# A change to a kernel

A Trainium2 kernel in raw Bass. Each change is traced through the code before it is run; then its result is given, and at the end why.

## The inputs

The reference program's inputs, by name, type and shape:

~~~text
x: float32 [4, 512, 512]
ctx_1024: float32 [4, 512, 256]
L0_xattn_Wq: float32 [128, 256]
L0_xattn_bq: float32 [128]
L0_xattn_Wk: float32 [128, 256]
L0_xattn_bk: float32 [128]
L0_ffn_w1: float32 [2048, 512]
L0_ffn_b1: float32 [2048]
L0_ffn_w2: float32 [512, 2048]
L0_ffn_b2: float32 [512]
~~~

## The kernel

This version passes the check below. Parts that the changes do not touch are left out, as marked.

~~~python
from contextlib import ExitStack
import concourse.bass as bass
from concourse import mybir
from concourse.alu_op_type import AluOpType as ALU
ACT = mybir.ActivationFunctionType
AX = mybir.AxisListType
F32 = mybir.dt.float32
F16 = mybir.dt.float16
U8 = mybir.dt.uint8
I32 = mybir.dt.int32
LN_SCALE = 2.0 ** 10
PROB_SCALE = 2.0 ** 15
HIDDEN_TOP = 2.0 ** 14
LN_EPS = 1e-5
QUANT_EPS = 1e-8
WARM_UP = 10
WARM_UP_2 = 4
ROUND = 1.5 * 2.0 ** 23
def xattn_ffn(nc, x, ctx_in, Wq, bq, Wk, bk, w1, b1, w2, b2, out):
    B, L, D = x.shape
    C = ctx_in.shape[2]
    H = Wq.shape[0]
    F = w1.shape[0]
    P = 128
    NT = L // P
    NC = C // P
    ND = D // P
    NF = F // P
    Q = 4
    R = P // Q
    NCH = 8
    WN = F * D // P
    CH = WN // NCH
    GROUPS = NF // 4
    EARLY = 2
    LAST = B - 1
    B1, W1, W2 = 0, 1, 2
    assert ctx_in.shape[1] == L and D == L and H == P and D == ND * P and B == 4
    with ExitStack() as stack:
        def sb(name, shape, dt=F32):
            return stack.enter_context(nc.sbuf_tensor(name, shape, dt))
        def sem(name):
            return stack.enter_context(nc.semaphore(name))
        x_sb = sb("x_sb", [P, B, NT, D])
        w1_raw = sb("w1_raw", [P, NF, D])
        w2_raw = sb("w2_raw", [P, ND, F])
        w1T = sb("w1T", [P, NF, ND, P], F16)
        x2T = sb("x2T", [P, 2, 2, 2, ND, L // 2], F16)
        gT_hi = sb("gT_hi", [P, NF, L], F16)
        gT_lo = sb("gT_lo", [P, NF, L], F16)
        xn = sb("xn", [P, NT, D])
        probs = sb("probs", [P, NT, D])
        x2n = sb("x2n", [P, NT, D])
        W_raw = x2n[:, 0:2, 0:C]
        W_columns = W_raw.rearrange("p s (i k) -> p s k i", k=NC)
        ctx_sb = sb("ctx_sb", [P, L // R, C // Q])
        ctxT = sb("ctxT", [P, NC, L])
        qkT = sb("qkT", [P, 2, L])
        WT = sb("WT", [P, 2, NC, H])
        abs_out = sb("abs_out", [P, CH], U8)
        b2_sb = sb("b2_sb", [P, D])
        ident = sb("ident", [P, P])
        ones = sb("ones", [P, P])
        b1_rows = ones[0:NF]
        b1_col = sb("b1_col", [P, NF])
        b1_abs = sb("b1_abs", [P, NF])
        bqk = sb("bqk", [P, 2])
        bound = sb("bound", [P, 1])
        h_scale = sb("h_scale", [P, 1])
# ... lines 70 to 91 left out
        ST = 2 * NT * D
# ... lines 93 to 96 left out
        N_TERNARY = 4
        def x2_stage(b):
            return lo_stage[:, 0] if b == 0 else w1_stage[:, b % 2]
        def xn_stage(b):
            return w2_stage[:, 0]
        def probs_stage(b):
            return w2_stage[:, 1]
        def stage_tile(stage, v, t):
            return stage[:, v].rearrange("p (j t m) -> p t j m", j=ND, t=NT)[:, t]
        def x2_stage_tile(b, v, t):
            return x2_stage(b)[:, v].rearrange("p (h j t m) -> p h t j m", h=2, j=ND, t=NT // 2)[:, t // 2, t % 2]
        def by_blocks(tile):
            return tile.rearrange("p (j m) -> p j m", j=ND)
        turned = [w1T[:].rearrange("p k j f -> p (k j f)"), gT_hi[:].rearrange("p k t -> p (k t)"),
                  w2_flat.bitcast(F16)[:, 2 * ST:4 * ST]]
        def turned_half(b, n):
            return turned[min(b, EARLY)][:, n * ST:(n + 1) * ST].rearrange("p (v j t) -> p v j t", v=2, j=ND)
        def xnT(b):
            return turned_half(b, 0)
        def probsT(b):
            return turned_half(b, 1)
        ps_t = [stack.enter_context(nc.psum_tensor(f"ps_t{i}", [P, L], F32)) for i in range(4)]
        ps_e = [stack.enter_context(nc.psum_tensor(f"ps_e{i}", [P, L], F32)) for i in range(4)]
        W_here, b1_here, bqk_here, ctx_here = sem("W_here"), sem("b1_here"), sem("bqk_here"), sem("ctx_here")
        x_here = [sem(f"x_here{b}") for b in range(B)]
        w_here = [[sem(f"w{m + 1}_here{h}") for h in range(2)] for m in range(2)]
        b2_here, out_done = sem("b2_here"), sem("out_done")
        w1T_here = [sem(f"w1T_here{c}") for c in range(NCH)]
        w2T_here = [sem(f"w2T_here{c}") for c in range(NCH)]
        x2T_here = [sem(f"x2T_here{b}") for b in range(B)]
        xnT_here = [sem(f"xnT_here{b}") for b in range(EARLY, B)]
        probsT_here = [sem(f"probsT_here{b}") for b in range(EARLY, B)]
        ident_zero, ident_done = sem("ident_zero"), sem("ident_done")
        rstd_done, xn_done = sem("rstd_done"), sem("xn_done")
        rstd2_done, x2n_done = sem("rstd2_done"), sem("x2n_done")
        scaled, rounded = sem("scaled"), sem("rounded")
        probs_done, b2_added = sem("probs_done"), sem("b2_added")
        WT_ready, b1T_ready, total_ready = sem("WT_ready"), sem("b1T_ready"), sem("total_ready")
        qk_ready, scores_ready = sem("qk_ready"), sem("scores_ready")
        xnT_ready, probsT_ready, attn_ready = sem("xnT_ready"), sem("probsT_ready"), sem("attn_ready")
        hidden_ready, y_ready = sem("hidden_ready"), sem("y_ready")
        WT_done, qkT_done, exp_done, abs_done = sem("WT_done"), sem("qkT_done"), sem("exp_done"), sem("abs_done")
        probsT_hi_done, xnT_hi_done = sem("probsT_hi_done"), sem("xnT_hi_done")
        x2_hi_done, xn_hi_done, probs_hi_done = sem("x2_hi_done"), sem("xn_hi_done"), sem("probs_hi_done")
        gelu_done, gT_hi_done = sem("gelu_done"), sem("gT_hi_done")
        zeros_done, ones_done = sem("zeros_done"), sem("ones_done")
        ln_step, ln2_step, minus_half_done = sem("ln_step"), sem("ln2_step"), sem("minus_half_done")
        xn0_read = sem("xn0_read")
        ctxT_ready, b1_col_done, b1_abs_done = sem("ctxT_ready"), sem("b1_col_done"), sem("b1_abs_done")
        stats_done, mv_done = sem("stats_done"), sem("mv_done")
        stats2_done, mv2_done = sem("stats2_done"), sem("mv2_done")
        max_done, inv_done, x2_done, y_done = sem("max_done"), sem("inv_done"), sem("x2_done"), sem("y_done")
        abs_row_done, total_read, inv_scale_done = sem("abs_row_done"), sem("total_read"), sem("inv_scale_done")
        tern_done = sem("tern_done")
        bound_step, h_scale_done = sem("bound_step"), sem("h_scale_done")
        x2_lo_done, xn_lo_done, probs_lo_done = sem("x2_lo_done"), sem("xn_lo_done"), sem("probs_lo_done")
        bank_read = [sem(f"bank_read{j}") for j in range(4)]
        N_PROBS0, N_XN1, N_PROBS1 = 0, 1, 2
        def n_hidden(b, g):
            return 3 + GROUPS * b + g
        def xn_bank(b, j):
            return ps_e[j] if b == 0 else ps_t[j]
        def qk_bank(b, s):
            return ps_t[s] if b in (1, EARLY) else ps_e[s]
        def scores_bank(b, t):
            return ps_e[t] if b <= EARLY else ps_e[t % 2]
        def chunk_source(m, c):
            if m == 0:
                return w1_flat[:, c * CH:(c + 1) * CH]
            return w2_raw[:, :, 2 * P * c:2 * P * (c + 1)]
        def chunk_whole(m, c):
            src = chunk_source(m, c)
            if m == 0:
                return src.bitcast(F16)[:, 0:CH]
            return src.bitcast(F16)[:, :, 0:2 * P]
        HALVES = (slice(0, D // 2), slice(D // 2, D))
        LAST_BANKS = (ps_e[3], ps_e[0])
        def y_bank(b, t):
            return ps_e[t] if b == 0 else ps_e[2 + t % 2]
        def attn_bank(b, t):
            return ps_e[t] if b < EARLY else ps_e[t % 2]
        x_tiles = x.rearrange("b (t p) d -> b p t d", p=P)
        ctx_view = ctx_in.rearrange("b (tb r) (q c) -> b q r tb c", r=R, q=Q)
        out_tiles = out.rearrange("b (t p) d -> b p t d", p=P)
        w_views = [w1.rearrange("(k p) d -> p k d", p=P), w2.rearrange("(j p) f -> p j f", p=P)]
        b1_view = b1.rearrange("(k c) -> k c", k=NF)
        raws = [w1_raw, w2_raw]
        block = stack.enter_context(nc.Block())
        @block.sync
        def _(sp):
            def load_ctx(b):
                if b:
                    sp.wait_ge(ctxT_ready, b)
                for q in range(Q):
                    sp.dma_start(ctx_sb[q * R:(q + 1) * R], ctx_view[b, q]).then_inc(ctx_here, 16)
            def load_x(b):
                sp.dma_start(x_sb[:, b], x_tiles[b]).then_inc(x_here[b], 16)
            def load_w(m, h):
                n = raws[m].shape[1] // 4
                for i in (2 * h, 2 * h + 1):
                    sp.dma_start(raws[m][:, i * n:(i + 1) * n, :], w_views[m][:, i * n:(i + 1) * n, :]).then_inc(w_here[m][h], 16)
            def turn(dst, stage, v, here):
                sp.dma_start_transpose(dst[:, v].rearrange("p j (t k) -> p (j t) k", t=NT), stage[:, v]).then_inc(here, 16)
            def turn_x2(b):
                if b >= 2:
                    sp.wait_ge(hidden_ready, NF * (b - 1))
                for v, done in enumerate((x2_hi_done, x2_lo_done)):
                    sp.wait_ge(done, NT * (b + 1))
                    sp.dma_start_transpose(x2T[:, b % 2, v].rearrange("p h j (t k) -> p (h j t) k", k=P),
                                           x2_stage(b)[:, v]).then_inc(x2T_here[b], 16)
            def turn_first_x2(h):
                for v, done in enumerate((x2_hi_done, x2_lo_done)):
                    sp.wait_ge(done, NT // 2 * (h + 1))
                    sp.dma_start_transpose(x2T[:, 0, v, h].rearrange("p j (t k) -> p (j t) k", k=P),
                                           x2_stage(0)[:, v, h * NT * D // 2:(h + 1) * NT * D // 2]).then_inc(x2T_here[0], 16)
            def turn_xn(b):
                if b > EARLY:
                    sp.wait_ge(attn_ready, NT * b)
                sp.wait_ge(xn_hi_done, NT * (b - EARLY + 1))
                turn(xnT(b), xn_stage(b), 0, xnT_here[b - EARLY])
                sp.wait_ge(xn_lo_done, NT * (b - EARLY + 1))
                turn(xnT(b), xn_stage(b), 1, xnT_here[b - EARLY])
            def turn_probs(b):
                sp.wait_ge(probs_hi_done, NT * (b - EARLY + 1))
                turn(probsT(b), probs_stage(b), 0, probsT_here[b - EARLY])
                sp.wait_ge(probs_lo_done, NT * (b - EARLY + 1))
                turn(probsT(b), probs_stage(b), 1, probsT_here[b - EARLY])
            def turn_w1(c):
                sp.wait_ge(tern_done, c + 1)
                sp.dma_start_transpose(w1T[:, 2 * c:2 * c + 2].rearrange("p k j f -> p (k j) f"),
                                       chunk_whole(0, c)).then_inc(w1T_here[c], 16)
            def turn_w2(c):
                if c == 0:
                    for n in range(NCH // 2):
                        sp.wait_ge(w1T_here[n], 16)
                sp.wait_ge(tern_done, NCH + c + 1)
                sp.dma_start_transpose(w2T[:, 2 * c:2 * c + 2].rearrange("p k (j e) -> p (k j) e", j=ND),
                                       w2_ternary[:, c % N_TERNARY]).then_inc(w2T_here[c], 16)
            def store(b, tiles=range(NT)):
                for t in tiles:
                    sp.wait_ge(y_done, NT * b + t + 1)
                    sp.dma_start(out_tiles[b, :, t], x_sb[:, b, t]).then_inc(out_done, 16)
            load_ctx(0)
            load_x(0)
            sp.dma_start(bqk[:, 0:1], bq.rearrange("(p a) -> p a", a=1)).then_inc(bqk_here, 16)
            sp.dma_start(bqk[:, 1:2], bk.rearrange("(p a) -> p a", a=1)).then_inc(bqk_here, 16)
            load_ctx(1)
            load_x(1)
            load_w(0, 0)
            load_w(0, 1)
            load_w(1, 0)
            load_w(1, 1)
            load_ctx(2)
            sp.dma_start(b2_sb[:], b2.rearrange("(a d) -> a d", a=1).to_broadcast([P, D])).then_inc(b2_here, 16)
            load_x(2)
            load_x(3)
            turn_first_x2(0)
            turn_w1(0)
            turn_first_x2(1)
# ... lines 256 to 271 left out
            for n, columns in enumerate(HALVES):
                sp.wait_ge(y_done, NT * B + n)
                sp.dma_start(out_tiles[LAST, :, NT - 1, columns], x_sb[:, LAST, NT - 1, columns]).then_inc(out_done, 16)
            sp.wait_ge(out_done, 16 * (B * NT + 1))
        @block.gpsimd
        def _(pool):
            def inverse_std(c, ve, r, step, n, done):
                pool.wait_ge(step, 2 * n + 2)
                nc.gpsimd.tensor_tensor(r[:, c], ve[:, c], minus_half[:, c], ALU.pow).then_inc(done, 1)
                pool.wait_ge(done, n + 1)
            def layernorm(b):
                inverse_std(slice(0, NT), var_eps, rstd, ln_step, b, rstd_done)
                if 0 < b <= EARLY:
                    pool.wait_ge(xnT_ready, ND * b)
                elif b > EARLY:
                    pool.wait_ge(xn_hi_done, NT * (b - EARLY))
                    pool.wait_ge(xn_lo_done, NT * (b - EARLY))
                for t in range(NT):
                    nc.gpsimd.tensor_scalar(xn[:, t], x_sb[:, b, t], neg_mean[:, t:t + 1], rstd[:, t:t + 1],
                                            ALU.add, ALU.mult).then_inc(xn_done, 1)
            def layernorm2(b, tiles=range(NT), step=None):
                inverse_std(slice(tiles[0], tiles[-1] + 1), var_eps2, rstd2, ln2_step, b + 1 if step is None else step,
                            rstd2_done)
                if b:
                    pool.wait_ge(x2_hi_done, NT * b)
                    pool.wait_ge(x2_lo_done, NT * b)
                else:
                    pool.wait_ge(WT_ready, 1)
                for t in tiles:
                    nc.gpsimd.tensor_scalar(x2n[:, t], x_sb[:, b, t], neg_mean2[:, t:t + 1], rstd2[:, t:t + 1],
                                            ALU.add, ALU.mult).then_inc(x2n_done, 1)
            def normalise_probs(b):
                for t in range(NT):
                    pool.wait_ge(inv_done, NT * b + t + 1)
                    nc.gpsimd.tensor_scalar(probs[:, t], probs[:, t], row_inv[:, t:t + 1], PROB_SCALE,
                                            ALU.mult, ALU.mult).then_inc(probs_done, 1)
            def add_b2(b):
                if b == 0:
                    pool.wait_ge(b2_here, 16)
                for t in range(NT):
                    pool.wait_ge(x2n_done, NT * b + t + 1)
                    nc.gpsimd.tensor_tensor(x_sb[:, b, t], x_sb[:, b, t], b2_sb[:], ALU.add).then_inc(b2_added, 1)
            def round_weights(m):
                pool.wait_ge(inv_scale_done, m + 1)
                for c in range(NCH):
                    src = chunk_source(m, c)
                    nc.gpsimd.tensor_scalar(src, src, inv_scale[:, m:m + 1], ROUND, ALU.mult,
                                            ALU.add).then_inc(scaled, 1)
                    pool.wait_ge(scaled, NCH * m + c + 1)
                    nc.gpsimd.tensor_scalar(chunk_whole(m, c), src, -ROUND, 1.0, ALU.add,
                                            ALU.mult).then_inc(rounded, 1)
            nc.gpsimd.memset(ident[:], 0.0).then_inc(ident_zero, 1)
            pool.wait_ge(ident_zero, 1)
            nc.gpsimd.affine_select(out=ident[:], in_=ident[:], compare_op=ALU.not_equal, fill=1.0, base=0,
# ... lines 326 to 336 left out
            layernorm2(1)
            layernorm(2)
            normalise_probs(2)
            add_b2(1)
            layernorm2(2)
            layernorm(3)
            normalise_probs(3)
            add_b2(2)
            layernorm2(3)
            add_b2(3)
        @block.tensor
        def _(pe):
            def warm_up(times):
                for _ in range(times):
                    nc.tensor.matmul(ps_e[0][:], gT_lo[:, 0, 0:P], gT_lo[:, 0], start=True, stop=True)
            def project(b, free):
                pe.wait_ge(ctxT_ready, b + 1)
                for s in range(2):
                    free(s)
                    for k in range(NC):
                        mm = nc.tensor.matmul(qk_bank(b, s)[:], WT[:, s, k], ctxT[:, k], start=(k == 0),
                                              stop=(k == NC - 1))
                    mm.then_inc(qk_ready, 1)
            def scores(b, tiles, free):
                pe.wait_ge(qkT_done, 2 * b + 2)
                for t in tiles:
                    free(t)
                    nc.tensor.matmul(scores_bank(b, t)[:], qkT[:, 0, t * P:(t + 1) * P], qkT[:, 1], start=True,
                                     stop=True).then_inc(scores_ready, 1)
            def turn_xn(b):
                pe.wait_ge(xn_done, NT * b + NT)
                for j in range(ND):
                    if b:
                        pe.wait_ge(bank_read[j], N_XN1)
                    else:
                        pe.wait_ge(exp_done, j + 1)
                    for t in range(NT):
                        mm = nc.tensor.transpose(xn_bank(b, j)[:, t * P:(t + 1) * P], xn[:, t, j * P:(j + 1) * P], ident[:])
                    mm.then_inc(xnT_ready, 1)
            def turn_probs(b):
                pe.wait_ge(probs_done, NT * b + NT)
                for j in range(NT):
                    if b:
                        pe.wait_ge(bank_read[j], N_PROBS1)
                    elif j < 2:
                        pe.wait_ge(qkT_done, 2 + j + 1)
                    elif j == 3:
                        pe.wait_ge(total_read, B1 + 1)
                    for t in range(NT):
                        mm = nc.tensor.transpose(ps_t[j][:, t * P:(t + 1) * P], probs[:, t, j * P:(j + 1) * P], ident[:])
                    mm.then_inc(probsT_ready, 1)
            def total(m, bank):
                pe.wait_ge(ones_done, 1)
                pe.wait_ge(abs_row_done, m + 1)
                nc.tensor.matmul(bank[:, 0:1], ones[:], abs_row[:, m:m + 1], start=True, stop=True).then_inc(total_ready, 1)
            def attend(b, free, tiles):
                for t in tiles:
                    free(t)
                    for n, (u, v) in enumerate(((0, 0), (1, 0), (0, 1))):
                        for j in range(NT):
                            if t == 0 and b < EARLY:
# ... lines 398 to 405 left out
                                if n == 2:
                                    pe.wait_ge(bank_read[j], (N_PROBS1 if b else N_PROBS0) + 1)
                            if t == 0 and b >= EARLY and n == 0 and j == 0:
                                pe.wait_ge(xnT_here[b - EARLY], 32)
                                pe.wait_ge(probsT_here[b - EARLY], 32)
                            mm = nc.tensor.matmul(attn_bank(b, t)[:], xnT(b)[:, u, j, t * P:(t + 1) * P],
                                                  probsT(b)[:, v, j], start=(n == 0 and j == 0),
                                                  stop=(n == 2 and j == NT - 1))
                    mm.then_inc(attn_ready, 1)
            def hidden(b, g):
                if g == 0:
                    pe.wait_ge(x2T_here[b], 32 if b else 64)
                for t in range(4):
                    if b == 0 and t % 2 == 0:
# ... lines 420 to 424 left out
                    for v in range(2):
                        for j in range(ND):
                            mm = nc.tensor.matmul(ps_t[t][:], w1T[:, k, j], x2T[:, b % 2, v, :, j],
                                                  start=(v == 0 and j == 0), stop=(v == 1 and j == ND - 1))
                    mm.then_inc(hidden_ready, 1)
            def first_output():
                for k in range(NF):
# ... lines 432 to 434 left out
                    for t in range(NT):
                        if k == 0:
                            pe.wait_ge(exp_done, NT * EARLY + t + 1)
                        for part in (gT_hi, gT_lo):
                            mm = nc.tensor.matmul(y_bank(0, t)[:], part[:, k, t * P:(t + 1) * P], w2T[:, k],
                                                  start=(k == 0 and part is gT_hi), stop=(k == NF - 1 and part is gT_lo))
                        if k == NF - 1:
                            mm.then_inc(y_ready, 1)
            def output(b, t):
                pe.wait_ge(y_done, NT * b + t - 1)
                for k in range(NF):
                    if t == 0:
                        pe.wait_ge(bank_read[k % 4], n_hidden(b, k // 4) + 1)
                    for part in (gT_hi, gT_lo):
                        mm = nc.tensor.matmul(y_bank(b, t)[:], part[:, k, t * P:(t + 1) * P], w2T[:, k],
                                              start=(k == 0 and part is gT_hi), stop=(k == NF - 1 and part is gT_lo))
                mm.then_inc(y_ready, 1)
            def last_output(half, columns):
                for k in range(NF):
                    for part in (gT_hi, gT_lo):
                        mm = nc.tensor.matmul(LAST_BANKS[half][:, columns], part[:, k, (NT - 1) * P:NT * P],
                                              w2T[:, k, columns], start=(k == 0 and part is gT_hi),
                                              stop=(k == NF - 1 and part is gT_lo))
                mm.then_inc(y_ready, 1)
            pe.wait_ge(zeros_done, 1)
            warm_up(WARM_UP)
            pe.wait_ge(ident_done, 1)
            pe.wait_ge(W_here, 16 * 2)
            for s in range(2):
                for k in range(NC):
                    mm = nc.tensor.transpose(ps_e[2][:, (2 * s + k) * P:(2 * s + k + 1) * P],
                                             W_columns[:, s, k], ident[:])
            mm.then_inc(WT_ready, 1)
            pe.wait_ge(b1_here, 16)
            nc.tensor.transpose(ps_e[3][:, 0:NF], b1_rows[:], ident[0:NF, 0:NF]).then_inc(b1T_ready, 1)
            warm_up(WARM_UP_2)
            pe.wait_ge(WT_done, 1)
            project(0, lambda s: None)
            total(B1, ps_t[3])
            def free(t):
                if t == 3:
                    pe.wait_ge(b1_col_done, 1)
            scores(0, range(NT), free)
            project(1, lambda k: None)
            turn_xn(0)
            turn_probs(0)
            scores(1, range(NT), lambda t: pe.wait_ge(xn0_read, t + 1))
            turn_xn(1)
            attend(0, lambda t: pe.wait_ge(exp_done, NT + t + 1), [0, 1])
            turn_probs(1)
            attend(0, lambda t: pe.wait_ge(exp_done, NT + t + 1), [2, 3])
            pe.wait_ge(bank_read[3], N_PROBS1 + 1)
            total(W1, ps_t[3])
            attend(1, lambda t: pe.wait_ge(x2_done, t + 1), range(3))
            project(2, lambda s: pe.wait_ge(bank_read[s], N_PROBS1 + 1))
            attend(1, lambda t: pe.wait_ge(x2_done, t + 1), [3])
            pe.wait_ge(total_read, W1 + 1)
            total(W2, ps_t[3])
            scores(2, range(NT), lambda t: pe.wait_ge(x2_done, NT + t + 1))
            def scores_free(b):
                def free(t):
                    if t >= 2:
                        pe.wait_ge(exp_done, NT * b + t - 1)
                return free
            def attend_free(b):
                def free(t):
                    if b == EARLY and t < 2:
                        pe.wait_ge(y_done, t + 1)
                    elif t < 2:
                        pe.wait_ge(exp_done, NT * b + t + 3)
                    else:
                        pe.wait_ge(x2_done, NT * b + t - 1)
                return free
# ... lines 508 to 510 left out
            for b in (1, 2):
# ... lines 512 to 519 left out
                if b == 1:
                    project(3, lambda s: pe.wait_ge(x2_done, NT * 2 + s + 3))
                    output(b, 0)
                    scores(3, (0, 1), scores_free(3))
# ... lines 524 to 530 left out
            for g in range(GROUPS):
                hidden(LAST, g)
            for t in range(NT - 1):
                output(LAST, t)
            for half, columns in enumerate(HALVES):
                if half == 0:
                    pe.wait_ge(y_done, NT * LAST + 2)
                else:
                    pe.wait_ge(x2_done, NT * B)
                last_output(half, columns)
        @block.scalar
        def _(act):
            def copy_qk(b):
                for s in range(2):
                    act.wait_ge(qk_ready, 2 * b + s + 1)
                    nc.scalar.activation(qkT[:, s], qk_bank(b, s)[:], ACT.Identity,
                                         bias=bqk[:, s:s + 1]).then_inc(qkT_done, 1)
            def exps(b, tiles=range(NT)):
                for t in tiles:
                    act.wait_ge(max_done, NT * b + t + 1)
                    nc.scalar.activation(probs[:, t], scores_bank(b, t)[:], ACT.Exp, bias=row_max[:, t:t + 1],
                                         accum_out=row_sum[:, t:t + 1]).then_inc(exp_done, 1)
            def high_turned_probs(b):
                for j in range(NT):
                    act.wait_ge(probsT_ready, NT * b + j + 1)
                    nc.scalar.copy(probsT(b)[:, 0, j], ps_t[j][:]).then_inc(probsT_hi_done, 1)
            def high_turned_xn(b):
                for j in range(ND):
                    act.wait_ge(xnT_ready, ND * b + j + 1)
                    nc.scalar.copy(xnT(b)[:, 0, j], xn_bank(b, j)[:]).then_inc(xnT_hi_done, 1)
            def high_x2(b, tiles=range(NT)):
                if b == 1:
                    act.wait_ge(w1T_here[6], 16)
                    act.wait_ge(w1T_here[7], 16)
                elif b == 2:
                    for n in range(N_TERNARY):
                        act.wait_ge(w2T_here[NCH - 1 - n], 16)
                elif b == 3:
                    act.wait_ge(x2T_here[1], 32)
                for t in tiles:
                    act.wait_ge(x2n_done, NT * b + t + 1)
                    nc.scalar.copy(x2_stage_tile(b, 0, t), by_blocks(x2n[:, t])).then_inc(x2_hi_done, 1)
            def high_xn(b):
                if b == EARLY:
                    act.wait_ge(tern_done, 2 * NCH)
                else:
                    act.wait_ge(xnT_here[0], 32)
                    act.wait_ge(probsT_here[0], 32)
                for t in range(NT):
                    act.wait_ge(xn_done, NT * b + t + 1)
                    nc.scalar.copy(stage_tile(xn_stage(b), 0, t), by_blocks(xn[:, t])).then_inc(xn_hi_done, 1)
            def high_probs(b):
                for t in range(NT):
                    act.wait_ge(probs_done, NT * b + t + 1)
                    nc.scalar.copy(stage_tile(probs_stage(b), 0, t), by_blocks(probs[:, t])).then_inc(probs_hi_done, 1)
            def sum_abs(m, chunks):
                flat = raws[m][:].rearrange("p a b -> p (a b)")
                for c in chunks:
                    if c % (NCH // 2) == 0:
                        act.wait_ge(w_here[m][c // (NCH // 2)], 16 * 2)
                    if m or c:
                        act.wait_ge(abs_done, NCH * m + c)
                    nc.scalar.activation(abs_out[:], flat[:, c * CH:(c + 1) * CH], ACT.Abs,
                                         accum_out=abs_sum[:, m, c:c + 1]).then_inc(abs_done, 1)
            def gelus(b, g):
                for pair in range(2):
                    for t in (2 * pair, 2 * pair + 1):
                        k = 4 * g + t
                        act.wait_ge(hidden_ready, NF * b + k + 1)
                        nc.scalar.activation(ps_t[t][:], ps_t[t][:], ACT.Gelu, scale=1.0 / LN_SCALE,
                                             bias=b1_col[:, k:k + 1]).then_inc(gelu_done, 1)
                    for t in (2 * pair, 2 * pair + 1):
                        k = 4 * g + t
                        act.wait_ge(gelu_done, NF * b + k + 1)
                        nc.scalar.activation(gT_hi[:, k], ps_t[t][:], ACT.Identity,
                                             scale=h_scale[:, 0:1]).then_inc(gT_hi_done, 1)
            act.dma_start(W_raw[:, 0, :], Wq).then_inc(W_here, 16)
            act.dma_start(W_raw[:, 1, :], Wk).then_inc(W_here, 16)
            act.dma_start(b1_rows[:], b1_view).then_inc(b1_here, 16)
            act.wait_ge(WT_ready, 1)
            nc.scalar.copy(WT[:].rearrange("p s k h -> p (s k h)"), ps_e[2][:]).then_inc(WT_done, 1)
            act.wait_ge(bqk_here, 16 * 2)
            copy_qk(0)
            exps(0)
            copy_qk(1)
            high_turned_xn(0)
            high_turned_probs(0)
            sum_abs(0, (0, 1))
            exps(1)
            high_turned_xn(1)
            sum_abs(0, (2, 3, 4, 5))
            high_turned_probs(1)
            sum_abs(0, (6, 7))
            high_x2(0, (0, 1))
            sum_abs(1, (0, 1, 2))
# ... lines 626 to 629 left out
            exps(2)
            act.wait_ge(h_scale_done, 1)
            for g in range(GROUPS):
                gelus(0, g)
# ... lines 634 to 639 left out
            high_x2(2)
            exps(3, (0, 1))
            high_xn(3)
            exps(3, (2, 3))
            high_probs(3)
            for g in range(GROUPS):
                gelus(2, g)
            high_x2(3)
            for g in range(GROUPS):
                gelus(3, g)
        @block.vector
        def _(dve):
            def turn_ctx(b):
                dve.wait_ge(ctx_here, 16 * Q * (b + 1))
                if b:
                    dve.wait_ge(qk_ready, 2 * b)
                nc.vector.transpose(ctxT[:].rearrange("p k (tb r) -> p tb k r", r=R),
                                    ctx_sb[:].rearrange("p tb (c k) -> p tb k c", c=R)).then_inc(ctxT_ready, 1)
            def low_turned_probs(b, tiles=range(NT)):
                for j in tiles:
                    dve.wait_ge(probsT_hi_done, NT * b + j + 1)
                    nc.vector.tensor_tensor(probsT(b)[:, 1, j], ps_t[j][:], probsT(b)[:, 0, j],
                                            ALU.subtract).then_inc(bank_read[j], 1)
            def low_turned_xn(b):
                for j in range(ND):
                    dve.wait_ge(xnT_hi_done, ND * b + j + 1)
                    nc.vector.tensor_tensor(xnT(b)[:, 1, j], xn_bank(b, j)[:], xnT(b)[:, 0, j],
                                            ALU.subtract).then_inc(bank_read[j] if b else xn0_read, 1)
            def low_x2(b, tiles=range(NT)):
                if b == 3:
                    dve.wait_ge(x2T_here[1], 32)
                for t in tiles:
                    dve.wait_ge(x2_hi_done, NT * b + t + 1)
                    nc.vector.tensor_tensor(x2_stage_tile(b, 1, t), by_blocks(x2n[:, t]),
                                            x2_stage_tile(b, 0, t), ALU.subtract).then_inc(x2_lo_done, 1)
            def low_xn(b):
                if b > EARLY:
                    dve.wait_ge(xnT_here[0], 32)
                    dve.wait_ge(probsT_here[0], 32)
                for t in range(NT):
                    dve.wait_ge(xn_hi_done, NT * (b - EARLY) + t + 1)
                    nc.vector.tensor_tensor(stage_tile(xn_stage(b), 1, t), by_blocks(xn[:, t]),
                                            stage_tile(xn_stage(b), 0, t), ALU.subtract).then_inc(xn_lo_done, 1)
            def low_probs(b):
                for t in range(NT):
                    dve.wait_ge(probs_hi_done, NT * (b - EARLY) + t + 1)
                    nc.vector.tensor_tensor(stage_tile(probs_stage(b), 1, t), by_blocks(probs[:, t]),
                                            stage_tile(probs_stage(b), 0, t), ALU.subtract).then_inc(probs_lo_done, 1)
            def maximum(b, t):
                dve.wait_ge(scores_ready, NT * b + t + 1)
                nc.vector.tensor_reduce(row_max[:, t:t + 1], scores_bank(b, t)[:], AX.X, ALU.max,
                                        negate=True).then_inc(max_done, 1)
            def inverse(b, t):
                dve.wait_ge(exp_done, NT * b + t + 1)
                nc.vector.reciprocal(row_inv[:, t:t + 1], row_sum[:, t:t + 1]).then_inc(inv_done, 1)
            def scaled_moments(c, mv_t, ve, nm, step):
                nc.vector.tensor_scalar(ve[:, c], mv_t[:, c, 1], LN_EPS, LN_SCALE ** -2, ALU.add, ALU.mult).then_inc(step, 1)
                nc.vector.tensor_scalar(nm[:, c], mv_t[:, c, 0], -1.0, None, ALU.mult).then_inc(step, 1)
            def moments(b):
                dve.wait_ge(x_here[b], 16)
                for t in range(NT):
                    nc.vector.bn_stats(stats[:, t], x_sb[:, b, t]).then_inc(stats_done, 1)
                for t in range(NT):
                    dve.wait_ge(stats_done, NT * b + t + 1)
                    nc.vector.bn_aggr(mv[:, t], stats[:, t]).then_inc(mv_done, 1)
                if b:
                    dve.wait_ge(xn_done, NT * b)
                dve.wait_ge(mv_done, NT * (b + 1))
                scaled_moments(slice(0, NT), mv, var_eps, neg_mean, ln_step)
            def residual(b, t):
                dve.wait_ge(attn_ready, NT * b + t + 1)
                nc.vector.scalar_tensor_tensor(out=x_sb[:, b, t], in0=attn_bank(b, t)[:],
                                               scalar=1.0 / (LN_SCALE * PROB_SCALE), in1=x_sb[:, b, t],
                                               op0=ALU.mult, op1=ALU.add).then_inc(x2_done, 1)
            def moments2(b, t):
                dve.wait_ge(x2_done, NT * b + t + 1)
                nc.vector.bn_stats(stats2[:, t], x_sb[:, b, t]).then_inc(stats2_done, 1)
            def aggregate2(b, tiles=range(NT)):
                for t in tiles:
                    dve.wait_ge(stats2_done, NT * b + t + 1)
                    nc.vector.bn_aggr(mv2[:, t], stats2[:, t]).then_inc(mv2_done, 1)
                c = slice(tiles[0], tiles[-1] + 1)
                if b:
                    dve.wait_ge(x2n_done, NT * b)
                dve.wait_ge(mv2_done, NT * b + c.stop)
                scaled_moments(c, mv2, var_eps2, neg_mean2, ln2_step)
            def abs_rows(m):
                dve.wait_ge(abs_done, NCH * m)
                nc.vector.tensor_reduce(abs_row[:, m:m + 1], abs_sum[:, m - 1], AX.X, ALU.add).then_inc(abs_row_done, 1)
            def quantiser_scale(m, bank):
                dve.wait_ge(total_ready, m + 1)
                nc.vector.tensor_scalar(scale[:, m - 1:m], bank[:, 0:1], 1.0 / (F * D), QUANT_EPS,
                                        ALU.mult, ALU.max).then_inc(total_read, 1)
                dve.wait_ge(total_read, m + 1)
                nc.vector.reciprocal(inv_scale[:, m - 1:m], scale[:, m - 1:m]).then_inc(inv_scale_done, 1)
            def b1_columns():
                dve.wait_ge(b1T_ready, 1)
                nc.vector.tensor_copy(b1_col[:], ps_e[3][:, 0:NF]).then_inc(b1_col_done, 1)
                nc.vector.memset(ones[:], 1.0).then_inc(ones_done, 1)
                dve.wait_ge(b1_col_done, 1)
                nc.vector.tensor_scalar(b1_abs[:].bitcast(I32), b1_col[:].bitcast(I32), 0x7FFFFFFF, None,
                                        ALU.bitwise_and).then_inc(b1_abs_done, 1)
                dve.wait_ge(b1_abs_done, 1)
                nc.vector.tensor_reduce(abs_row[:, B1:B1 + 1], b1_abs[:], AX.X, ALU.add).then_inc(abs_row_done, 1)
            def scale_gelu():
                dve.wait_ge(total_ready, B1 + 1)
                nc.vector.tensor_scalar(bound[:], ps_t[3][:, 0:1], float(D + 1), None, ALU.add).then_inc(total_read, 1)
                dve.wait_ge(total_read, B1 + 1)
                nc.vector.tensor_scalar(bound[:].bitcast(I32), bound[:].bitcast(I32), 0x7F800000, None,
                                        ALU.bitwise_and).then_inc(bound_step, 1)
                dve.wait_ge(bound_step, 1)
                nc.vector.tensor_scalar(h_unscale[:], bound[:], 1.0 / HIDDEN_TOP, None, ALU.mult).then_inc(bound_step, 1)
                dve.wait_ge(bound_step, 2)
                nc.vector.reciprocal(h_scale[:], h_unscale[:]).then_inc(h_scale_done, 1)
# ... lines 754 to 768 left out
            def low_gelus(b, tiles):
                for k in tiles:
                    t = k % 4
                    dve.wait_ge(gT_hi_done, NF * b + k + 1)
                    nc.vector.scalar_tensor_tensor(out=gT_lo[:, k], in0=ps_t[t][:], scalar=h_scale[:, 0:1],
                                                   in1=gT_hi[:, k], op0=ALU.mult, op1=ALU.subtract).then_inc(bank_read[t], 1)
            def result(b, t):
                dve.wait_ge(y_ready, NT * b + t + 1)
                dve.wait_ge(b2_added, NT * b + t + 1)
                nc.vector.scalar_tensor_tensor(out=x_sb[:, b, t], in0=y_bank(b, t)[:],
                                               scalar=h_unscale[:, 0:1], in1=x_sb[:, b, t],
                                               op0=ALU.mult, op1=ALU.add).then_inc(y_done, 1)
            nc.vector.memset(gT_lo[:, 0], 0.0).then_inc(zeros_done, 1)
            nc.vector.memset(minus_half[:], -0.5).then_inc(minus_half_done, 1)
            turn_ctx(0)
            b1_columns()
            moments(0)
            turn_ctx(1)
            scale_gelu()
            maximum(0, 0)
            maximum(0, 1)
            maximum(0, 2)
            inverse(0, 0)
            maximum(0, 3)
            for t in range(1, NT):
                inverse(0, t)
            moments(1)
# ... lines 796 to 925 left out
_INS = ["x", "ctx_1024", "L0_xattn_Wq", "L0_xattn_bq", "L0_xattn_Wk", "L0_xattn_bk",
        "L0_ffn_w1", "L0_ffn_b1", "L0_ffn_w2", "L0_ffn_b2"]
def kernel(**inputs):
# ... lines 929 to 933 left out
    for name in _INS:
        a = np.ascontiguousarray(inputs[name])
        arrays[f"in_{name}"] = a
        args.append(nc.dram_tensor(f"in_{name}", a.shape, mybir.dt.from_np(a.dtype), kind="ExternalInput").ap())
    shape = arrays["in_x"].shape
    out = nc.dram_tensor("out", shape, F32, kind="ExternalOutput").ap()
# ... lines 940 to 943 left out
~~~

## The check

Each version is built for the chip and then run in the instruction-level simulator with its race detector on. The run must end, and the outputs must be finite and agree with the reference within bounds. A version can fail by a data race, a semaphore race, a deadlock, NaN or inf, wrong values, a read of memory that it has not written, or a refusal by the build. The simulator fills memory that was never written with NaN and refuses most reads of bytes that still belong to an earlier tile.

## Change 1, to the kernel above

~~~diff
--- before.py
+++ after.py
@@ -14,7 +14,6 @@
 LN_EPS = 1e-5
 QUANT_EPS = 1e-8
 WARM_UP = 10
-WARM_UP_2 = 4
 ROUND = 1.5 * 2.0 ** 23
 def xattn_ffn(nc, x, ctx_in, Wq, bq, Wk, bk, w1, b1, w2, b2, out):
     B, L, D = x.shape
@@ -54,6 +53,8 @@
         W_raw = x2n[:, 0:2, 0:C]
         W_columns = W_raw.rearrange("p s (i k) -> p s k i", k=NC)
         ctx_sb = sb("ctx_sb", [P, L // R, C // Q])
+        ctx0_rows = ctx_sb[:].rearrange("p a b -> p (a b)").rearrange("p (t c) -> p t c", t=NT)
+        ctx0_columns = ctx0_rows.rearrange("p t (i k) -> p t k i", k=NC)
         ctxT = sb("ctxT", [P, NC, L])
         qkT = sb("qkT", [P, 2, L])
         WT = sb("WT", [P, 2, NC, H])
@@ -118,6 +119,7 @@
         ps_t = [stack.enter_context(nc.psum_tensor(f"ps_t{i}", [P, L], F32)) for i in range(4)]
         ps_e = [stack.enter_context(nc.psum_tensor(f"ps_e{i}", [P, L], F32)) for i in range(4)]
         W_here, b1_here, bqk_here, ctx_here = sem("W_here"), sem("b1_here"), sem("bqk_here"), sem("ctx_here")
+        ctx0_here = [sem(f"ctx0_here{h}") for h in range(2)]
         x_here = [sem(f"x_here{b}") for b in range(B)]
         w_here = [[sem(f"w{m + 1}_here{h}") for h in range(2)] for m in range(2)]
         b2_here, out_done = sem("b2_here"), sem("out_done")
@@ -132,6 +134,7 @@
         scaled, rounded = sem("scaled"), sem("rounded")
         probs_done, b2_added = sem("probs_done"), sem("b2_added")
         WT_ready, b1T_ready, total_ready = sem("WT_ready"), sem("b1T_ready"), sem("total_ready")
+        ctx0T_ready = sem("ctx0T_ready")
         qk_ready, scores_ready = sem("qk_ready"), sem("scores_ready")
         xnT_ready, probsT_ready, attn_ready = sem("xnT_ready"), sem("probsT_ready"), sem("attn_ready")
         hidden_ready, y_ready = sem("hidden_ready"), sem("y_ready")
@@ -142,6 +145,7 @@
         zeros_done, ones_done = sem("zeros_done"), sem("ones_done")
         ln_step, ln2_step, minus_half_done = sem("ln_step"), sem("ln2_step"), sem("minus_half_done")
         xn0_read = sem("xn0_read")
+        ctx0T_done = sem("ctx0T_done")
         ctxT_ready, b1_col_done, b1_abs_done = sem("ctxT_ready"), sem("b1_col_done"), sem("b1_abs_done")
         stats_done, mv_done = sem("stats_done"), sem("mv_done")
         stats2_done, mv2_done = sem("stats2_done"), sem("mv2_done")
@@ -157,7 +161,9 @@
         def xn_bank(b, j):
             return ps_e[j] if b == 0 else ps_t[j]
         def qk_bank(b, s):
-            return ps_t[s] if b in (1, EARLY) else ps_e[s]
+            if b == 0:
+                return ps_t[2 + s]
+            return ps_t[s] if b <= EARLY else ps_e[s]
         def scores_bank(b, t):
             return ps_e[t] if b <= EARLY else ps_e[t % 2]
         def chunk_source(m, c):
@@ -184,9 +190,12 @@
         block = stack.enter_context(nc.Block())
         @block.sync
         def _(sp):
+            def load_ctx0():
+                rows = ctx_in[0].rearrange("(t p) c -> p t c", p=P)
+                for h in range(2):
+                    sp.dma_start(ctx0_rows[:, 2 * h:2 * h + 2], rows[:, 2 * h:2 * h + 2]).then_inc(ctx0_here[h], 16)
             def load_ctx(b):
-                if b:
-                    sp.wait_ge(ctxT_ready, b)
+                sp.wait_ge(ctxT_ready, b)
                 for q in range(Q):
                     sp.dma_start(ctx_sb[q * R:(q + 1) * R], ctx_view[b, q]).then_inc(ctx_here, 16)
             def load_x(b):
@@ -236,10 +245,10 @@
                 for t in tiles:
                     sp.wait_ge(y_done, NT * b + t + 1)
                     sp.dma_start(out_tiles[b, :, t], x_sb[:, b, t]).then_inc(out_done, 16)
-            load_ctx(0)
-            load_x(0)
+            load_ctx0()
             sp.dma_start(bqk[:, 0:1], bq.rearrange("(p a) -> p a", a=1)).then_inc(bqk_here, 16)
             sp.dma_start(bqk[:, 1:2], bk.rearrange("(p a) -> p a", a=1)).then_inc(bqk_here, 16)
+            load_x(0)
             load_ctx(1)
             load_x(1)
             load_w(0, 0)
@@ -346,9 +355,22 @@
             add_b2(3)
         @block.tensor
         def _(pe):
-            def warm_up(times):
-                for _ in range(times):
-                    nc.tensor.matmul(ps_e[0][:], gT_lo[:, 0, 0:P], gT_lo[:, 0], start=True, stop=True)
+            def first_projection():
+                for h in range(2):
+                    pe.wait_ge(ctx0_here[h], 16)
+                    for k in range(NC):
+                        for t in (2 * h, 2 * h + 1):
+                            mm = nc.tensor.transpose(ps_t[k][:, t * P:(t + 1) * P], ctx0_columns[:, t, k], ident[:])
+                        if h == 1:
+                            mm.then_inc(ctx0T_ready, 1)
+                pe.wait_ge(WT_done, 1)
+                pe.wait_ge(ctx0T_done, 1)
+                for s in (1, 0):
+                    nc.tensor.matmul(qk_bank(0, s)[:], WT[:, s, 0], ctxT[:, 0], start=True, stop=False)
+                pe.wait_ge(ctxT_ready, 1)
+                for s in (1, 0):
+                    nc.tensor.matmul(qk_bank(0, s)[:], WT[:, s, 1], ctxT[:, 1], start=False,
+                                     stop=True).then_inc(qk_ready, 1)
             def project(b, free):
                 pe.wait_ge(ctxT_ready, b + 1)
                 for s in range(2):
@@ -358,7 +380,7 @@
                                               stop=(k == NC - 1))
                     mm.then_inc(qk_ready, 1)
             def scores(b, tiles, free):
-                pe.wait_ge(qkT_done, 2 * b + 2)
+                pe.wait_ge(qkT_done, 2 * b + 3 if b else 2)
                 for t in tiles:
                     free(t)
                     nc.tensor.matmul(scores_bank(b, t)[:], qkT[:, 0, t * P:(t + 1) * P], qkT[:, 1], start=True,
@@ -379,7 +401,7 @@
                     if b:
                         pe.wait_ge(bank_read[j], N_PROBS1)
                     elif j < 2:
-                        pe.wait_ge(qkT_done, 2 + j + 1)
+                        pe.wait_ge(qkT_done, 3 + j + 1)
                     elif j == 3:
                         pe.wait_ge(total_read, B1 + 1)
                     for t in range(NT):
@@ -457,7 +479,8 @@
                                               stop=(k == NF - 1 and part is gT_lo))
                 mm.then_inc(y_ready, 1)
             pe.wait_ge(zeros_done, 1)
-            warm_up(WARM_UP)
+            for _ in range(WARM_UP):
+                nc.tensor.matmul(ps_e[0][:], gT_lo[:, 0, 0:P], gT_lo[:, 0], start=True, stop=True)
             pe.wait_ge(ident_done, 1)
             pe.wait_ge(W_here, 16 * 2)
             for s in range(2):
@@ -465,16 +488,16 @@
                     mm = nc.tensor.transpose(ps_e[2][:, (2 * s + k) * P:(2 * s + k + 1) * P],
                                              W_columns[:, s, k], ident[:])
             mm.then_inc(WT_ready, 1)
+            first_projection()
             pe.wait_ge(b1_here, 16)
             nc.tensor.transpose(ps_e[3][:, 0:NF], b1_rows[:], ident[0:NF, 0:NF]).then_inc(b1T_ready, 1)
-            warm_up(WARM_UP_2)
-            pe.wait_ge(WT_done, 1)
-            project(0, lambda s: None)
-            total(B1, ps_t[3])
             def free(t):
-                if t == 3:
+                if t == 1:
+                    pe.wait_ge(qkT_done, 3)
+                elif t == 3:
                     pe.wait_ge(b1_col_done, 1)
             scores(0, range(NT), free)
+            total(B1, ps_t[3])
             project(1, lambda k: None)
             turn_xn(0)
             turn_probs(0)
@@ -540,6 +563,11 @@
                 last_output(half, columns)
         @block.scalar
         def _(act):
+            def copy_first_qk():
+                for s, columns, n in ((1, slice(0, L), 1), (0, slice(0, P), 2), (0, slice(P, L), 2)):
+                    act.wait_ge(qk_ready, n)
+                    nc.scalar.activation(qkT[:, s, columns], qk_bank(0, s)[:, columns], ACT.Identity,
+                                         bias=bqk[:, s:s + 1]).then_inc(qkT_done, 1)
             def copy_qk(b):
                 for s in range(2):
                     act.wait_ge(qk_ready, 2 * b + s + 1)
@@ -610,7 +638,7 @@
             act.wait_ge(WT_ready, 1)
             nc.scalar.copy(WT[:].rearrange("p s k h -> p (s k h)"), ps_e[2][:]).then_inc(WT_done, 1)
             act.wait_ge(bqk_here, 16 * 2)
-            copy_qk(0)
+            copy_first_qk()
             exps(0)
             copy_qk(1)
             high_turned_xn(0)
@@ -649,10 +677,13 @@
                 gelus(3, g)
         @block.vector
         def _(dve):
+            def copy_turned_ctx0():
+                for k, done in enumerate((ctx0T_done, ctxT_ready)):
+                    dve.wait_ge(ctx0T_ready, k + 1)
+                    nc.vector.tensor_copy(ctxT[:, k], ps_t[k][:]).then_inc(done, 1)
             def turn_ctx(b):
-                dve.wait_ge(ctx_here, 16 * Q * (b + 1))
-                if b:
-                    dve.wait_ge(qk_ready, 2 * b)
+                dve.wait_ge(ctx_here, 16 * Q * b)
+                dve.wait_ge(qk_ready, 2 * b)
                 nc.vector.transpose(ctxT[:].rearrange("p k (tb r) -> p tb k r", r=R),
                                     ctx_sb[:].rearrange("p tb (c k) -> p tb k c", c=R)).then_inc(ctxT_ready, 1)
             def low_turned_probs(b, tiles=range(NT)):
@@ -780,7 +811,7 @@
                                                op0=ALU.mult, op1=ALU.add).then_inc(y_done, 1)
             nc.vector.memset(gT_lo[:, 0], 0.0).then_inc(zeros_done, 1)
             nc.vector.memset(minus_half[:], -0.5).then_inc(minus_half_done, 1)
-            turn_ctx(0)
+            copy_turned_ctx0()
             b1_columns()
             moments(0)
             turn_ctx(1)
~~~

### Trace

**1. The hunks in order.**
- `WARM_UP_2` goes.
- `ctx0_rows` and `ctx0_columns` are new views of `ctx_sb`.
- New semaphores: `ctx0_here[0..1]`, `ctx0T_ready`, `ctx0T_done`.
- `qk_bank(0, s)` moves from `ps_e[s]` to `ps_t[2 + s]`.
- SP: `load_ctx0` loads in two DMAs, `load_ctx` always waits, and `load_x(0)` comes after the bqk loads.
- PE: `first_projection` transposes ctx 0 into `ps_t[0]`/`ps_t[1]` and projects into `ps_t[3]`/`ps_t[2]`.
- PE: `scores` and `turn_probs` shift their `qkT_done` counts. The second warm-up goes, and `total(B1, ps_t[3])` follows `scores(0)`.
- ACT: `copy_first_qk` increments `qkT_done` three times.
- DVE: `copy_turned_ctx0` replaces `turn_ctx(0)`, and `turn_ctx` waits for `16 * Q * b`.

**2. Shapes and the channel order.** `(2 * s + k) * P` must fill the 512 columns of `ps_e[2]`, so NC=2 and C=256; L=512, NT=4. `ctx_sb` holds 16*64=1024 elements per partition, and `ctx0_rows` needs 4*256=1024. Does the new layout give the old `ctxT`? Old: partition q*32+c received channel q*64+2c+k, which is 2i+k with i=q*32+c. New: `"p t (i k) -> p t k i"` takes channel 2i+k to partition i after the transpose, and column t*128+p is token t*128+p, as in `rows`. `W_columns` uses the same (i k) split, so the contraction pairs up. Batches 1 to 3 keep the old path and land in the same order.

**3. Operands.** The transposes read fp32 SBUF with an 8-byte step and write fp32 PSUM, as the `W_columns` ones do. `tensor_copy` reads one PSUM tensor and writes SBUF fp32, which is legal on VectorE. The new ACT copies read PSUM slices `0:128` and `128:512` and write `qkT`. Both DMAs keep the partition in dim 0 on the SBUF side.

**4. The ctx 0 transposes.** At h=0, after `ctx0_here[0]` ≥ 16, tiles 0 and 1 go to both banks. At h=1, k=0 writes tiles 2 and 3 and raises `ctx0T_ready` to 1, then k=1 raises it to 2. Can DVE read a bank that PE still writes? It reads `ps_t[0]` at 1, when PE has only `ps_t[1]` left to write, and `ps_t[1]` at 2. The Trainium skill's tensor engine page says matmuls complete in program order, so the increment on the last one covers the earlier ones. Repeated start flags clear only the written-bits, and nothing accumulates in these two banks. No collision follows.

**5. The projection.** `ctx0T_done` ≥ 1 covers `ctxT[:, 0]`; `ctxT_ready` ≥ 1 covers `ctxT[:, 1]`; `WT_done` covers WT. Two groups are open at once, one in `ps_t[3]` and one in `ps_t[2]`. Does the second start clear the first's bits? The PSUM page of the Trainium skill limits the zero region to one bank, and these are two banks, so the k=1 matmuls with `start=False` add correctly. `qk_ready` becomes 1 for s=1 and 2 for s=0.

**6. ACT and `qkT_done`.** `copy_first_qk` reads `ps_t[3]` at `qk_ready` 1 while PE goes on to write `ps_t[2]` and `ps_e[3]`, then reads `ps_t[2]` at 2. Values of `qkT_done`: 1 for K whole, 2 for Q columns 0:128, 3 for the rest. `scores(0)` waits for 2, and t=0 reads exactly `qkT[:, 0, 0:128]` and K; t=1 waits for 3, which also covers t=2 and t=3. `copy_qk(1)` gives 4 and 5, and `scores(1)` waits for 5. For b=2 the wait is 7, for b=3 it is 9; both are the totals after the respective copies. `copy_qk(1)` still waits for `qk_ready` 3 and 4, which PE reaches after `scores(0)` has read `qkT`.

**7. Score banks.** `scores(0)` writes `ps_e[0..3]`. `ps_e[0]` was touched by PE warm-up only. `ps_e[2]` was read by ACT's WT copy, and PE has waited for `WT_done`. `ps_e[3]` was read by DVE, and t=3 waits for `b1_col_done`. `ps_e[1]` is fresh.

**8. Reuse of `ps_t`.** `total(B1)` writes `ps_t[3]` column 0; its last reader, ACT, finished at `qkT_done` 1, and PE has seen 3. DVE's `scale_gelu` reads it at `total_ready` 1. `project(1)` writes `ps_t[0]` and `ps_t[1]` with no `free` wait; their last readers were the DVE copies, and PE has waited for `ctx0T_done` and `ctxT_ready`. `turn_probs(0)`: j=0 waits for 4, j=1 for 5, the two reads of `copy_qk(1)`. j=2 has no wait of its own. Is `ps_t[2]` still being read by ACT? That read counted as 3, passed already. j=3 waits for `total_read`.

**9. Overwriting `ctx_sb` and `ctxT`.** `load_ctx(1)` waits for `ctxT_ready` 1, posted by the k=1 copy, which waited for `ctx0T_ready` 2, after all eight transposes and both loads. `ctx_here` then holds 64 after batch 1 and 128 after batch 2; `turn_ctx(b)` waits for 64*b. Could batch 2's DMAs fill batch 1's count? They wait for `ctxT_ready` 2, posted by `turn_ctx(1)` itself. `turn_ctx(1)` overwrites `ctxT` after `qk_ready` 2, when all four projection matmuls are done. The later `turn_ctx` and `load_ctx` calls are partly left out; their counts follow the same formulas.

**10. Cycles.** SP issues ctx 0 and bqk unconditionally. DVE reaches the ctx 0 copies after two memsets. PE needs `ctx0_here`, ACT's `WT_done`, then DVE's two copies. ACT needs `WT_ready` first, then bqk and `qk_ready`. DVE then waits for `b1T_ready`, which PE issues right after the projection without waiting for DVE. `scores(0)` t=3 needs `b1_col_done`; `total` needs `ones_done` and `abs_row_done`, all inside `b1_columns`. DVE's `moments(0)` needs x 0, issued before SP's wait for `ctxT_ready`. `turn_ctx(1)` needs `qk_ready` 2 and batch 1's loads. `scale_gelu` needs `total`, and no score before it needs a maximum. No cycle appears.

**11. Removals.** The second warm-up was only a reader of `gT_lo` and a writer of `ps_e[0]`; its `WT_done` wait moved into `first_projection`. `b1_rows` in `ones` is overwritten only after `b1T_ready`, as before. No printed line still names `warm_up` or `WARM_UP_2`. A `qkT_done` wait in unprinted lines cannot be checked.

**12. Weighing.** Every moved bank and shifted count closes. The riskiest new access is `project(1)` writing `ps_t[0]`/`ps_t[1]` with a free that does nothing; `pe.wait_ge(ctxT_ready, 1)` in `first_projection` closes it. Next is `turn_probs(0)` at j=2, closed by the wait for 5 at j=1. The forecast is a pass, with the left-out lines as the remaining doubt.

Verdict before the run: it passes the check (chance of passing: 90 in 100).

### Result

The version passed the check. It also gave the right result on a Trainium2 chip.

## Why change 1 passed

A near version failed with a data race:

~~~text
PsumBankConflict: PSUM bank conflict (core 0): PE WRITE(ps_e0) and the earlier Activation READ(ps_e0) both use PSUM bank 4, partitions 0-31, and nothing orders them: the earlier instruction is Activation instruction #7 and engine PE is only synchronized with Activation instructions through #6.
Prior Instruction I-2045 : ACT Activation wait:S[qk_ready]>=2 out=[dt.float32@qkT_set+128:[[1024, 128], [1, 384]]] in=[dt.float32@ps_e0_set+128:[[512, 128], [1, 384]], dt.float32@bqk_set:[[2, 128], [1, 1]], 1, 0] func=ActivationFunctionType.Identity  update:S[qkT_done]++1
[cut]
~~~

From that version to this one:

~~~diff
--- before.py
+++ after.py
@@ -162,5 +162,7 @@
             return ps_e[j] if b == 0 else ps_t[j]
         def qk_bank(b, s):
-            return ps_t[s] if b in (1, EARLY) else ps_e[s]
+            if b == 0:
+                return ps_t[2 + s]
+            return ps_t[s] if b <= EARLY else ps_e[s]
         def scores_bank(b, t):
             return ps_e[t] if b <= EARLY else ps_e[t % 2]
~~~

It could most easily have broken where `scores(0)` writes a bank that ACT is still copying Q out of. `scores` now waits only for `qkT_done` 2 before t=0. At that count ACT has finished K and Q columns 0:128. The third copy, of columns 128:512, may still be running.

In this version `qk_bank(0, s)` is `ps_t[2 + s]`, so that copy reads `ps_t[2]`, while the t=0 score goes to `ps_e[0]`. The t=1 score waits for `qkT_done` 3. The first later write to the projection banks is `total(B1, ps_t[3])`, which comes after that wait.

In the near version `qk_bank(0, 0)` was `ps_e[0]`, the same bank as `scores_bank(0, 0)`. Its message shows exactly this: ACT's read of `ps_e0` from column 128, 384 columns, waiting for `qk_ready` 2, against a PE write of `ps_e0`. PE was synchronized through ACT instruction #6, and the read is #7. The printed part of the message does not name the PE instruction. In the code, the only PE write to `ps_e[0]` after the wait for `qkT_done` 2 and before the wait for 3 is the t=0 score matmul.

The deciding rule is in the message and on the skill's PSUM page: two engines must not use one bank and quadrant unordered, even at different columns. The near version on a chip: not run.

The trace in hindsight. The forecast was right. Steps 6 and 7 decide it together: step 6 finds that t=0 needs only count 2, and step 7 lists the earlier users of `ps_e[0..3]`, none of them the third ACT copy. The trace never says outright that the move to `ps_t[2 + s]` is what makes the early start safe, and step 12 ranks `project(1)` as riskiest instead.



Steps 9 and 11 rested partly on left-out lines: the later `turn_ctx` and `load_ctx` calls, and any unprinted `qkT_done` wait. The pass settles both for the simulator, and the chip's right result agrees.

To carry over. When a copy out of PSUM is split so that a consumer may start after its first part, check that the consumer's output bank is not the bank the remaining part still reads, even at other columns.
